# A change to a kernel

A Trainium2 kernel in Tile for eight cores. Each change is traced through the code before it is run; then its result is given, and at the end why.

## The inputs

From the reference program:

~~~python
kernel_name = 'mk_sandwich_d1_jaxref_r4_185ccd'
_drawn_inputs = setup_float32
def setup_float32(seed: int=0):
    np.random.seed(seed)
    _w = jnp.asarray
    def _L0_attn_setup():
        import jax, jax.numpy as jnp
        import numpy as np
        EMBED = 1024
        HEADS = 16
        HEAD_DIM = EMBED // HEADS
        ROT = 64
        B, S = (1, 512)
        MASK_VAL = -1000000000.0
        def _rotate_every_two(x):
            r = jnp.stack((x[..., 1::2], x[..., ::2]), axis=-1)
            return r.reshape(x.shape)
        def _fixed_pos_embedding(seq_len, rot_dim):
            inv_freq = 1.0 / 10000.0 ** (jnp.arange(0, rot_dim, 2, dtype=jnp.float32) / rot_dim)
            t = jnp.arange(seq_len, dtype=jnp.float32)
            sinusoid = jnp.einsum('i,j->ij', t, inv_freq)
            return (jnp.sin(sinusoid), jnp.cos(sinusoid))
        def _apply_rotary(x, sin, cos):
            sin = jnp.repeat(sin[None, :, None, :], 2, axis=3)
            cos = jnp.repeat(cos[None, :, None, :], 2, axis=3)
            return x * cos + _rotate_every_two(x) * sin
        key = jax.random.key(0)
        ks = jax.random.split(key, 5)
        sc = 0.02
        return {'hidden_states': jax.random.normal(ks[0], (B, S, EMBED), jnp.float32), 'Wq': jax.random.normal(ks[1], (EMBED, EMBED), jnp.float32) * sc, 'Wk': jax.random.normal(ks[2], (EMBED, EMBED), jnp.float32) * sc, 'Wv': jax.random.normal(ks[3], (EMBED, EMBED), jnp.float32) * sc, 'Wo': jax.random.normal(ks[4], (EMBED, EMBED), jnp.float32) * sc}
    _L0_attn_in = _L0_attn_setup()
    def _L0_ffn_setup():
        import jax, jax.numpy as jnp
        import numpy as np
        ALPHA = 32
        R = 16
        SCALING = ALPHA / R
        key = jax.random.key(0)
        k1, k2, k3, k4 = jax.random.split(key, 4)
        B_, S, D = (4, 512, 1024)
        H, r, O = (8, R, 1024)
        x = jax.random.normal(k1, (B_, S, D), dtype=jnp.float32)
        A = jax.random.normal(k2, (H, r, D), dtype=jnp.float32) * 0.02
        Bm = jax.random.normal(k3, (H, O, r), dtype=jnp.float32) * 0.02
        Wr = jax.random.normal(k4, (H, D), dtype=jnp.float32) * 0.02
        br = jnp.zeros((H,), dtype=jnp.float32)
        return {'x': x, 'A': A, 'B': Bm, 'Wr': Wr, 'br': br}
    _L0_ffn_in = _L0_ffn_setup()
    _d = {'L0_attn_hidden_states': _L0_attn_in['hidden_states'], 'L0_attn_Wq': _L0_attn_in['Wq'], 'L0_attn_Wk': _L0_attn_in['Wk'], 'L0_attn_Wv': _L0_attn_in['Wv'], 'L0_attn_Wo': _L0_attn_in['Wo'], 'L0_ffn_A': _L0_ffn_in['A'], 'L0_ffn_B': _L0_ffn_in['B'], 'L0_ffn_Wr': _L0_ffn_in['Wr'], 'L0_ffn_br': _L0_ffn_in['br']}
    _x0 = _d['L0_attn_hidden_states']
    _d['L0_attn_hidden_states'] = jax.random.normal(jax.random.fold_in(jax.random.key(0), 1), (4, 512, 1024), dtype=_x0.dtype)
    del _x0
    return _d
def setup_float32(seed=0):
    import zlib
    import numpy as np
    out = dict(_drawn_inputs(seed))
    spreads = {'L0_ffn_br': (0.0, 0.1)}
    factors = {}
    for name, (base, spread) in spreads.items():
        noise = np.random.default_rng([zlib.crc32(name.encode()), seed]).standard_normal(out[name].shape)
        drawn = base * np.exp(spread * noise) if base else spread * noise
        out[name] = jnp.asarray(drawn.astype(out[name].dtype))
    for name, factor in factors.items():
        out[name] = (out[name] * factor).astype(out[name].dtype)
    return out
def setup_inputs():
    return {k: jnp.asarray(v).astype(jnp.bfloat16) for k, v in setup_float32(0).items()}
~~~

## The kernel

This version passes the check below.

~~~python
import numpy as np
import ml_dtypes
from concourse import bass, mybir
from concourse.libnrt import (
    PhysicalAddress,
    get_dma_mask_from_physical,
    logical_to_physical_core_id,
)
ACT = mybir.ActivationFunctionType
OP = mybir.AluOpType
AX = mybir.AxisListType
ET = mybir.EngineType
BF = mybir.dt.bfloat16
F32 = mybir.dt.float32
EPS = 1e-5
NEG = -1.0e30
def input_shard_spec():
    return {
        "L0_attn_hidden_states": (("core_a", "core_b"), None, None),
        "L0_attn_Wq": (None, "hbm"),
        "L0_attn_Wk": (None, "hbm"),
        "L0_attn_Wv": (None, "hbm"),
    }
def _rope_table():
    inv = (1.0 / 10000.0 ** (np.arange(0, 64, 2, dtype=np.float32) / 64)).astype(np.float32)
    ang = np.arange(512, dtype=np.float32)[:, None] * inv[None, :]
    s, c = np.sin(ang), np.cos(ang)
    tab = np.zeros((128, 512), np.float32)
    for p in range(128):
        i = (p % 64) // 2
        tab[p] = (c[:, i] + s[:, i]) if p % 2 == 0 else (c[:, i] - s[:, i])
    return 0.25 * tab
def _consts():
    eye = np.eye(128, dtype=np.float32)
    basis = np.zeros((128, 128), np.float32)
    for i in range(0, 128, 2):
        basis[i, i] = basis[i, i + 1] = basis[i + 1, i] = 1.0
        basis[i + 1, i + 1] = -1.0
    r = np.arange(64)
    half = np.where(r[None, :] <= r[:, None], 0.0, NEG)
    lhs0, lhs1 = np.zeros((64, 128)), np.zeros((64, 128))
    lhs0[r, r] = 1.0
    lhs1[r[:63], 64 + r[:63]] = 1.0
    lhs1[63, 0:64] = 1.0
    rhs1 = half.copy()
    rhs1[63] = NEG
    low = np.tile(np.concatenate([lhs0, lhs1, half, rhs1], axis=1), (2, 1))
    return np.concatenate([eye, basis, low], axis=1).astype(ml_dtypes.bfloat16)
def _perm():
    eye = np.eye(128, dtype=np.float32)
    return np.concatenate([eye, np.roll(eye, 64, axis=1)], axis=0).astype(ml_dtypes.bfloat16)
def _pair():
    q = np.arange(128)
    same = np.where(q[:, None] % 64 == q[None, :] % 64, 1.0, 0.0)
    return np.stack([same / 2, np.eye(128) - same / 2, same / 1024], axis=1).astype(np.float32)
def _route(arm, rank):
    ph = logical_to_physical_core_id(arm.logical - arm.logical % 8 + rank, arm.node_id_4)
    return dict(
        pid=PhysicalAddress.from_phys(ph).pnc,
        routing_id=arm.pa.rid,
        dma_engine_mask=get_dma_mask_from_physical(arm.pa.phys, ph),
    )
def _engines(arm, src, dst):
    base = arm.logical - arm.logical % 8
    ps = logical_to_physical_core_id(base + src, arm.node_id_4)
    pd = logical_to_physical_core_id(base + dst, arm.node_id_4)
    return bin(get_dma_mask_from_physical(ps, pd)).count("1")
def kernel(tc, ins, outs):
    nc = tc.nc
    out = outs[0].ap().flatten_outer_dims()
    consts_d = nc.inline_tensor(_consts())
    rope_d = nc.inline_tensor(_rope_table())
    perm_d = nc.inline_tensor(_perm())
    pair_d = nc.inline_tensor(_pair())
    drams = dict(consts=consts_d, rope=rope_d, perm=perm_d, pair=pair_d)
    with (
        tc.sbuf_pool(name="w", bufs=1) as w,
        tc.sbuf_pool(name="wk", bufs=2) as wk,
        tc.sbuf_pool(name="sm", bufs=4) as sm,
        tc.psum_pool(name="ps", bufs=1) as ps,
    ):
        arecv = [w.tile([128, 4, 64], BF, name=f"arecv{t}") for t in range(4)]
        recv = [w.tile([128, 8, 512], BF, name=f"recv{t}") for t in range(4)]
        with tc.collective(
            replica_groups=[list(range(8))],
            shared_outs=[t[:] for t in arecv + recv],
            sems=8,
        ) as cc:
            _Kernel(tc, nc, ins, out, drams, w, wk, sm, ps, arecv, recv, cc).order()
class _Kernel:
    def __init__(self, tc, nc, ins, out, drams, w, wk, sm, ps, arecv, recv, cc):
        self.tc, self.nc, self.ins, self.out, self.d = tc, nc, ins, out, drams
        self.w, self.wk, self.sm, self.ps = w, wk, sm, ps
        self.arecv, self.recv, self.cc = arecv, recv, cc
    def load(self):
        nc, w, ins = self.nc, self.w, self.ins
        x = ins["L0_attn_hidden_states"]
        pid = nc.sync.partition_id()
        h = pid % 2
        self.xt = xt = w.tile([128, 4, 1024], BF, name="xt")
        self.cst = cst = w.tile([128, 5, 128], BF, name="cst")
        self.wv = w.tile([128, 8, 512], BF, name="wv")
        self.wkk = w.tile([128, 8, 512], BF, name="wkk")
        self.wq = w.tile([128, 8, 512], BF, name="wq")
        self.wo = w.tile([128, 8, 1024], BF, name="wo")
        self.rope = w.tile([128, 512], F32, name="rope")
        self.perm = w.tile([128, 128], BF, name="perm")
        self.pair = w.tile([128, 3, 128], F32, name="pair")
        self.xo = w.tile([128, 4, 512], BF, name="xo")
        self.bn = w.tile([128, 8, 128], BF, name="bn")
        self.an = w.tile([128, 1024], BF, name="an")
        self.wrn = w.tile([8, 1024], BF, name="wrn")
        self.brb = w.tile([128, 8], BF, name="brb")
        nc.scalar.preload_act_table_set("natural_log_exp_and_others")
        for t in range(2):
            nc.sync.dma_start(out=xt[:, t, :], in_=x[0, t * 128:(t + 1) * 128, :])
        nc.scalar.dma_start(out=cst[:], in_=self.d["consts"][:, :].rearrange("p (a c) -> p a c", a=5))
        v = ins["L0_attn_Wv"][:, :].rearrange("(k p) c -> p k c", p=128)
        for g in range(2):
            nc.sync.dma_start(out=self.wv[:, g * 4:(g + 1) * 4, :], in_=v[:, g * 4:(g + 1) * 4, :])
        for g in range(2):
            for tile, name in ((self.wkk, "L0_attn_Wk"), (self.wq, "L0_attn_Wq")):
                v = ins[name][:, :].rearrange("(k p) c -> p k c", p=128)
                nc.sync.dma_start(out=tile[:, :, g * 256:(g + 1) * 256], in_=v[:, :, g * 256:(g + 1) * 256])
            if g == 0:
                nc.sync.dma_start(out=self.rope[:], in_=self.d["rope"][:, :])
                for t in range(2, 4):
                    nc.sync.dma_start(out=xt[:, t, :], in_=x[0, t * 128:(t + 1) * 128, :])
        nc.sync.dma_start(out=self.an[:], in_=ins["L0_ffn_A"][:, :, :].rearrange("h r d -> (h r) d"))
        nc.sync.dma_start(out=self.wrn[:], in_=ins["L0_ffn_Wr"][:, :])
        nc.sync.dma_start(out=self.bn[:], in_=ins["L0_ffn_B"][:, :, :].rearrange("h (p i) r -> p h (i r)", p=128))
        nc.sync.dma_start(out=self.brb[:], in_=ins["L0_ffn_br"][:].unsqueeze(0).to_broadcast([128, 8]))
        nc.sync.dma_start(out=self.perm[:], in_=self.d["perm"][bass.ds(h * 128, 128), :])
        wod = ins["L0_attn_Wo"]
        for g in range(2):
            row = h * 512 if g == 0 else 512 - h * 512
            nc.sync.dma_start(
                out=self.wo[:, g * 4:(g + 1) * 4, :],
                in_=wod[bass.ds(row, 512), :].rearrange("(k p) c -> p k c", p=128),
            )
        nc.sync.dma_start(out=self.pair[:], in_=self.d["pair"][:, :, :])
        for t in range(4):
            for g in range(2):
                nc.sync.dma_start(out=self.xo[g * 64:(g + 1) * 64, t, :],
                                  in_=x[0, bass.ds(h * 64 + t * 128, 64), g * 512:(g + 1) * 512])
        self.ident, self.basis = cst[:, 0, :], cst[:, 1, :]
        self.eps = w.tile([128, 1], F32, name="eps")
        nc.gpsimd.memset(self.eps[:], EPS)
        self.vt = w.tile([128, 4, 512], BF, name="vt")
        self.xnT = w.tile([128, 8, 512], BF, name="xnT")
        self.kqT = w.tile([128, 4, 2, 512], BF, name="kqT")
    def bank(self, tag, shape, dt=F32, bufs=1):
        return self.ps.tile(shape, dt, name=tag, bufs=bufs)
    def wide(self, shape):
        self.turn += 1
        return self.bank("kq" if self.turn > 8 else ("kq", "y", "pp")[self.turn % 3], shape)
    def tr(self, shape):
        return self.ps.tile(shape, BF, name="tr")
    def rsqrt(self, v, eps=None):
        nc = self.nc
        lg = self.sm.tile([128, 1], F32, name="lg")
        nc.scalar.activation(lg[:], v, ACT.Ln, bias=self.eps[:] if eps is None else eps)
        rs = self.sm.tile([128, 1], F32, name="rs")
        nc.scalar.activation(rs[:], lg[:], ACT.Exp, scale=-0.5)
        return rs[:]
    def ln_stats(self, t):
        nc, sm, xt = self.nc, self.sm, self.xt
        st = sm.tile([128, 2, 6], F32, name="st")
        for g in range(2):
            nc.vector.bn_stats(st[:, g, :], xt[:, t, g * 512:(g + 1) * 512])
        mv = sm.tile([128, 2], F32, name="mv")
        nc.vector.bn_aggr(mv[:], st[:])
        r = self.rsqrt(mv[:, 1:2])
        xn = self.xn[t] = self.wk.tile([128, 1024], BF, name="xn", bufs=4)
        nc.vector.tensor_scalar(xn[:], xt[:, t, :], mv[:, 0:1], r, op0=OP.subtract, op1=OP.mult)
    def ln_flip(self, t):
        nc, xn = self.nc, self.xn[t]
        tr = self.bank("av" if t % 2 else "tr", [128, 8, 128], BF)
        for c in range(8):
            nc.tensor.transpose(tr[:, c, :], xn[:, c * 128:(c + 1) * 128], self.ident)
        nc.vector.tensor_copy(self.xnT[:, :, t * 128:(t + 1) * 128], tr[:])
    def vproj(self, t):
        nc = self.nc
        p = self.wide([128, 512])
        for c in range(8):
            nc.tensor.matmul(p[:], self.xnT[:, c, t * 128:(t + 1) * 128], self.wv[:, c, :], start=c == 0, stop=c == 7)
        nc.scalar.copy(self.vt[:, t, :], p[:])
    def kq_mm(self, j, u):
        nc = self.nc
        p = self.wide([128, 2, 256])
        for i, wt in enumerate((self.wkk, self.wq)):
            for c in range(8):
                nc.tensor.matmul(p[:, i, :], wt[:, c, j * 128:(j + 1) * 128], self.xnT[:, c, u * 256:(u + 1) * 256],
                                 start=c == 0, stop=c == 7)
        raw = self.wk.tile([128, 2, 256], BF, name="kqraw")
        nc.scalar.copy(raw[:], p[:])
        self.kqp[j, u] = p, raw
    def kq_rot(self, j, u):
        nc = self.nc
        p, raw = self.kqp.pop((j, u))
        nc.tensor.matmul(p[:].rearrange("p a b -> p (a b)"), self.basis, raw[:].rearrange("p a b -> p (a b)"),
                         start=True, stop=True)
        nc.vector.tensor_tensor(self.kqT[:, j, :, u * 256:(u + 1) * 256], p[:],
                                self.rope[:, u * 256:(u + 1) * 256].unsqueeze(1).to_broadcast([128, 2, 256]),
                                op=OP.mult)
    def scores(self, t, j):
        nc, kqT = self.nc, self.kqT
        if j == 0:
            self.ssum[t] = self.w.tile([128, 8], F32, name=f"ssum{t}")
        nk = 128 * (t + 1)
        s = [self.bank("s", [128, 512], bufs=3) for _ in range(2)]
        for e in range(2):
            r = slice(64 * e, 64 * e + 64)
            nc.tensor.matmul(s[e][:, 0:nk], kqT[r, j, 1, t * 128:(t + 1) * 128], kqT[r, j, 0, 0:nk],
                             start=True, stop=False, skip_group_check=True)
        for half in range(2):
            for e in range(2):
                r = slice(64 * e, 64 * e + 64)
                c0 = nk - 128 + 64 * half
                nc.tensor.matmul(s[e][:, c0:c0 + 64], self.cst[r, 2 + half, :],
                                 self.cst[r, 4, half * 64:(half + 1) * 64], start=False, stop=True,
                                 skip_group_check=True)
        p = self.wk.tile([128, 2, 512], BF, name="p", bufs=3)
        for e in range(2):
            nm = self.sm.tile([128, 1], F32, name="nm")
            nc.vector.tensor_reduce(nm[:], s[e][:, 0:nk], axis=AX.X, op=OP.max, negate=True)
            nc.scalar.activation(p[:, e, 0:nk], s[e][:, 0:nk], ACT.Exp, bias=nm[:],
                                 accum_out=self.ssum[t][:, 2 * j + e:2 * j + e + 1])
        self.probs[t, j] = p
    def flip(self, t, j):
        nc = self.nc
        p = self.probs.pop((t, j))
        tr = self.tr([128, 2, 4, 128])
        for e in range(2):
            for k in range(t + 1):
                nc.tensor.transpose(tr[:, e, k, :], p[:, e, k * 128:(k + 1) * 128], self.ident)
        pT = self.wk.tile([128, 2, 4, 128], BF, name="pT", bufs=3)
        if t > 1 and j % 2:
            nc.scalar.copy(pT[:, :, 0:t + 1, :], tr[:, :, 0:t + 1, :])
        else:
            nc.vector.tensor_copy(pT[:, :, 0:t + 1, :], tr[:, :, 0:t + 1, :])
        self.flips[t, j] = pT
    def values(self, t, j):
        nc = self.nc
        if j == 0:
            self.otok[t] = self.w.tile([128, 8, 64], BF, name=f"otok{t}")
        av = self.bank("av", [128, 2, 64])
        pT = self.flips.pop((t, j))
        for e in range(2):
            hd = 2 * j + e
            for k in range(t + 1):
                nc.tensor.matmul(av[:, e, :], pT[:, e, k, :], self.vt[:, k, hd * 64:(hd + 1) * 64],
                                 start=k == 0, stop=k == t, skip_group_check=True)
        rec = self.sm.tile([128, 2, 1], F32, name="rec")
        nc.vector.reciprocal(rec[:, :, 0], self.ssum[t][:, 2 * j:2 * j + 2])
        nc.vector.tensor_tensor(self.otok[t][:, 2 * j:2 * j + 2, :], av[:], rec[:].to_broadcast([128, 2, 64]),
                                op=OP.mult)
    def attn_close(self, t):
        nc, w = self.nc, self.w
        otok = self.otok[t]
        ot = otok[:].rearrange("p h d -> p (h d)")
        p = self.ps.tile([128, 4, 128], F32, name="tr")
        for c in range(4):
            nc.tensor.matmul(p[:, c, :], ot[:, c * 128:(c + 1) * 128], self.perm[:], start=True, stop=True,
                             skip_group_check=True)
        asend = w.tile([128, 4, 64], BF, name=f"asend{t}")
        aown = w.tile([128, 4, 64], BF, name=f"aown{t}")
        nc.vector.tensor_copy(asend[:], p[:, :, 64:128])
        nc.scalar.copy(aown[:], p[:, :, 0:64])
        return asend, aown
    def row_means(self):
        nc, w = self.nc, self.w
        self.amu = []
        for n, src in ((128, self.an), (8, self.wrn)):
            part = w.tile([n, 512], F32, name=f"apart{n}")
            nc.gpsimd.tensor_tensor(part[:], src[:, 0:512], src[:, 512:1024], op=OP.add)
            m = 256
            while m:
                nc.gpsimd.tensor_tensor(part[:, 0:m], part[:, 0:m], part[:, m:2 * m], op=OP.add)
                m //= 2
            self.amu.append(part[:, 0:1])
        self.bp = w.tile([128, 8, 8, 16], BF, name="bp")
        nc.gpsimd.tensor_copy(self.bp[:], self.bn[:].rearrange("p h (i r) -> p i h r", i=8))
    def prepare(self):
        nc, w = self.nc, self.w
        self.aw = aw = w.tile([128, 8, 136], BF, name="aw")
        self.bm = bm = w.tile([128, 1024], BF, name="bm")
        bp = self.bp
        for n, src, total in ((128, self.an, self.amu[0]), (8, self.wrn, self.amu[1])):
            mu = w.tile([n, 1], F32, name=f"amu{n}")
            nc.vector.tensor_scalar(mu[:], total, 1.0 / 1024.0, None, op0=OP.mult)
            nc.vector.tensor_scalar(src[:], src[:], mu[:], None, op0=OP.subtract)
        yield
        for n, src, col in ((128, self.an, 0), (8, self.wrn, 128)):
            tr = self.tr([128, 8, n])
            for c in range(8):
                nc.tensor.transpose(tr[:, c, :], src[:, c * 128:(c + 1) * 128], self.ident[0:n, 0:n])
            nc.vector.tensor_copy(aw[:, :, col:col + n], tr[:])
            yield
        mv = w.tile([128, 4, 2], F32, name="xomv")
        for t in range(4):
            st = self.sm.tile([128, 1, 6], F32, name="sto")
            nc.vector.bn_stats(st[:, 0, :], self.xo[:, t, :])
            nc.vector.bn_aggr(mv[:, t, :], st[:])
        yield
        p = self.bank("pp", [128, 8])
        nc.tensor.matmul(p[:], self.pair[:, 0, :], mv[:].rearrange("p a b -> p (a b)"), start=True, stop=True)
        self.mx = w.tile([128, 8], F32, name="mx")
        nc.vector.tensor_copy(self.mx[:], p[:])
        tr = self.tr([128, 8, 128])
        for i in range(8):
            nc.tensor.transpose(tr[:, i, :], bp[:, i, :, :].rearrange("p h r -> p (h r)"), self.ident)
        bsum = w.tile([128, 1], F32, name="bsum")
        braw = w.tile([128, 8, 128], BF, name="braw")
        nc.scalar.activation(braw[:], tr[:], ACT.Copy, accum_out=bsum[:])
        bmu = w.tile([128, 1], F32, name="bmu")
        nc.vector.tensor_scalar(bmu[:], bsum[:], 1.0 / 1024.0, None, op0=OP.mult)
        nc.vector.tensor_scalar(bm[:].rearrange("q (p i) -> q i p", i=8), braw[:], bmu[:], None, op0=OP.subtract)
        yield
        yield
        tr = self.tr([128, 8, 128])
        for c in range(8):
            nc.tensor.transpose(tr[:, c, :], bm[:, c * 128:(c + 1) * 128], self.ident)
        bT = w.tile([128, 8, 128], BF, name="bT")
        nc.vector.tensor_copy(bT[:], tr[:])
        yield
        g = self.bank("pp", [128, 128])
        for c in range(8):
            nc.tensor.matmul(g[:], bT[:, c, :], bT[:, c, :], start=c == 0, stop=c == 7)
        self.gram = w.tile([128, 2, 128], BF, name="gram")
        nc.vector.tensor_scalar(self.gram[:, 0, :], g[:], 1.0 / 1024.0, None, op0=OP.mult)
        nc.vector.scalar_tensor_tensor(self.gram[:, 1, :], g[:], 1.0 / 1024.0, self.gram[:, 0, :], op0=OP.mult,
                                       op1=OP.subtract)
    def post(self, t, aown):
        nc, sm, wk = self.nc, self.sm, self.wk
        yt, pt = (("y", "pp"), ("y", "pp"), ("kq", "s"), ("s", "s"))[t]
        nb = 3 if yt == "s" else 1
        y = self.bank(yt, [128, 512], bufs=nb)[:]
        pp = self.bank(pt, [128, 512], bufs=3 if pt == "s" else 1)[:]
        for c in range(8):
            src = aown if c < 4 else self.arecv[t]
            for g in range(2):
                nc.tensor.matmul(y[g * 64:(g + 1) * 64, :], src[:, c % 4, :], self.wo[:, c, g * 512:(g + 1) * 512],
                                 start=c == 0, stop=c == 7, skip_group_check=True)
        yield
        st = sm.tile([128, 1, 6], F32, name="sto")
        nc.vector.bn_stats(st[:, 0, :], y)
        mv = sm.tile([128, 2], F32, name="mv")
        nc.vector.bn_aggr(mv[:], st[:])
        nc.tensor.matmul(pp[:, 0:2], self.pair[:, 0, :], mv[:], start=True, stop=True, skip_group_check=True)
        nc.tensor.matmul(pp[:, 2:3], self.pair[:, 1, :], mv[:, 0:1], start=True, stop=True, skip_group_check=True)
        yield
        md = sm.tile([128, 3], F32, name="md")
        nc.vector.tensor_copy(md[:], pp[:, 0:3])
        v1 = sm.tile([128, 1], F32, name="v1")
        nc.vector.scalar_tensor_tensor(v1[:], md[:, 2:3], md[:, 2:3], md[:, 1:2], op0=OP.mult, op1=OP.add)
        r1 = self.rsqrt(v1[:])
        x1 = wk.tile([128, 512], BF, name="x1")
        nc.vector.scalar_tensor_tensor(x1[:], y, r1, self.xo[:, t, :], op0=OP.mult, op1=OP.add)
        m1 = sm.tile([128, 1], F32, name="m1")
        nc.vector.scalar_tensor_tensor(m1[:], md[:, 0:1], r1, self.mx[:, 2 * t:2 * t + 1], op0=OP.mult, op1=OP.add)
        tr = self.bank(yt, [128, 4, 128], BF, nb)
        for c in range(4):
            nc.tensor.transpose(tr[:, c, :], x1[:, c * 128:(c + 1) * 128], self.ident)
        x1T = wk.tile([128, 4, 128], BF, name="x1T")
        nc.vector.tensor_copy(x1T[:], tr[:])
        yield
        sq = sm.tile([128, 1], F32, name="sq")
        junk = wk.tile([128, 512], BF, name="junk2")
        nc.scalar.activation(junk[:], x1[:], ACT.Square, scale=-1.0, bias=m1[:], accum_out=sq[:])
        nc.tensor.matmul(pp[:, 4:5], self.pair[:, 2, :], sq[:], start=True, stop=True, skip_group_check=True)
        r2 = self.rsqrt(pp[:, 4:5])
        w2 = sm.tile([128, 1], F32, name="w2")
        nc.vector.tensor_scalar(w2[:], pp[:, 4:5], EPS, EPS / 256.0, op0=OP.add, op1=OP.mult)
        xc = wk.tile([128, 512], BF, name="xc")
        nc.vector.tensor_scalar(xc[:], x1[:], m1[:], self.mx[:, 2 * t:2 * t + 1], op0=OP.subtract, op1=OP.add)
        lw = pp[:, 8:144]
        for c in range(8):
            for dup in range(2):
                nc.tensor.matmul(lw[dup * 64:(dup + 1) * 64, :], x1T[:, c % 4, (c // 4) * 64:(c // 4 + 1) * 64],
                                 self.aw[:, c, :], start=c == 0, stop=c == 7, skip_group_check=True)
        z = sm.tile([128, 8], F32, name="z")
        nc.vector.scalar_tensor_tensor(z[:], lw[:, 128:136], r2, self.brb[:], op0=OP.mult, op1=OP.add)
        nz = sm.tile([128, 1], F32, name="nz")
        nc.vector.tensor_reduce(nz[:], z[:], axis=AX.X, op=OP.max, negate=True)
        ez = sm.tile([128, 8, 1], F32, name="ez")
        sz = sm.tile([128, 1], F32, name="sz")
        nc.scalar.activation(ez[:, :, 0], z[:], ACT.Exp, bias=nz[:], accum_out=sz[:])
        lo = wk.tile([128, 8, 16], BF, name="lo")
        nc.vector.tensor_tensor(lo[:], lw[:, 0:128].rearrange("p (h r) -> p h r", h=8),
                                ez[:].to_broadcast([128, 8, 16]), op=OP.mult)
        lof = lo[:].rearrange("p h r -> p (h r)")
        e3 = sm.tile([128, 1], F32, name="e3")
        nc.gpsimd.tensor_scalar(e3[:], sz[:], sz[:], w2[:], op0=OP.mult, op1=OP.mult)
        yield
        trl = self.bank(yt, [128, 128], BF, nb)
        nc.tensor.transpose(trl[:], lof, self.ident)
        loT = wk.tile([128, 128], BF, name="loT")
        nc.vector.tensor_copy(loT[:], trl[:])
        yield
        u = pp[:, 144:272]
        for i in range(2):
            nc.tensor.matmul(u, loT[:], self.gram[:, i, :], start=i == 0, stop=i == 1, skip_group_check=True)
        f = self.bank(yt, [128, 512], bufs=nb)[:]
        for g in range(2):
            nc.tensor.matmul(f[g * 64:(g + 1) * 64, :], loT[:, g * 64:(g + 1) * 64], self.bm[:, g * 512:(g + 1) * 512],
                             start=True, stop=True, skip_group_check=True)
        junk = wk.tile([128, 128], F32, name="junk3")
        q = sm.tile([128, 1], F32, name="q")
        nc.vector.tensor_tensor_reduce(junk[:], u, lof, 1.0, 0.0, OP.mult, OP.add, q[:])
        r3 = self.rsqrt(q[:], e3[:])
        nc.vector.scalar_tensor_tensor(self.recv[t][:, 0, :], f, r3, xc[:], op0=OP.mult, op1=OP.add)
    def exchange(self, xt=None, asend=None, gts=()):
        nc, cc = self.nc, self.cc
        outv = self.out.rearrange("(b t h k) c -> t k b h c", b=4, t=4, h=2)
        for arm in self.tc.SwitchCoreId([ET.Pool, ET.SP, ET.Activation] if gts else [ET.Pool]):
            r = arm.logical % 8
            if asend is not None:
                cc.remote_dma(self.arecv[xt][:], asend[:], remote_sem=cc.sems[xt], **_route(arm, r ^ 1))
                cc.wait_inc(cc.sems[xt], _engines(arm, r ^ 1, r), acquire=[self.arecv[xt][:]])
            for gt in gts:
                rv = self.recv[gt]
                if r:
                    cc.remote_dma(rv[:, r, :], rv[:, 0, :], remote_sem=cc.sems[4 + gt], **_route(arm, 0))
                    continue
                cc.wait_inc(cc.sems[4 + gt], sum(_engines(arm, q, 0) for q in range(1, 8)), acquire=[rv[:, 1:8, :]])
                for n in range(4):
                    g, hh = n // 2, n % 2
                    eng = nc.scalar if g and gt == 3 else nc.sync
                    eng.dma_start(out=outv[gt, :, :, hh, g * 512:(g + 1) * 512],
                                  in_=rv[g * 64:(g + 1) * 64, hh::2, :])
    def warm(self, n, tag="tr"):
        if not n:
            return
        d = self.bank(tag, [128, 512], bufs=3 if tag == "s" else 1)
        for _ in range(n):
            self.nc.tensor.matmul(d[:], self.dummy[:, 0:128], self.dummy[:], start=True, stop=True,
                                  skip_group_check=True)
    def order(self):
        self.kqp, self.probs, self.flips, self.ssum, self.otok, self.alive, self.posts = {}, {}, {}, {}, {}, [], []
        self.turn, self.xn = 0, {}
        self.dummy = self.w.tile([128, 512], BF, name="dummy")
        self.nc.vector.memset(self.dummy[:], 0.0)
        self.load()
        with self.tc.manual_schedule(engines={ET.PE, ET.Activation}):
            self.first()
        self.rest()
    def first(self):
        self.warm(11, "s")
        for t in range(2):
            self.ln_stats(t)
        self.ln_flip(0)
        self.warm(3, "s")
        self.ln_flip(1)
        for t in range(2):
            self.vproj(t)
        self.kq_mm(0, 0)
        for t in range(2, 4):
            self.ln_stats(t)
        self.kq_mm(1, 0)
        self.kq_rot(0, 0)
        self.kq_mm(2, 0)
        self.kq_rot(1, 0)
        self.row_means()
        for n in range(7):
            self.step(n)
    def advance(self):
        for g in list(self.posts):
            if next(g, self) is self:
                self.posts.remove(g)
    def rest(self):
        for n in range(7, 19):
            self.step(n)
        with self.tc.manual_schedule(engines={ET.PE}):
            while len(self.posts) > 1:
                self.advance()
                self.warm(1)
            self.exchange(gts=[2])
            while self.posts:
                self.advance()
                self.warm(2)
        self.exchange(gts=[3])
    def fill(self, n):
        if n in (1, 2):
            self.ln_flip(n + 1)
            if n == 1:
                self.kq_rot(3, 0)
            self.vproj(n + 1)
        kq = {0: (3, 0), 3: (0, 1), 5: (1, 1), 7: (2, 1), 9: (3, 1)}.get(n)
        if kq:
            self.kq_mm(*kq)
        rot = {0: (2, 0), 4: (0, 1), 6: (1, 1), 8: (2, 1), 10: (3, 1)}.get(n)
        if rot:
            self.kq_rot(*rot)
        if n == 4:
            self.posts.append(self.prepare())
        for _ in range(1 if n < 5 or n > 14 else 2):
            self.advance()
    def step(self, n):
        its = [(0, 0), (0, 1), (0, 2), (0, 3), (1, 0), (1, 1), (1, 2), (1, 3), (2, 0), (2, 1), (3, 0), (2, 2), (2, 3),
               (3, 1), (3, 2), (3, 3)]
        if n < 16:
            self.scores(*its[n])
        if 2 <= n < 18:
            self.flip(*its[n - 2])
        self.fill(n)
        if n >= 3:
            t, j = its[n - 3]
            self.values(t, j)
            if j == 3:
                asend, aown = self.attn_close(t)
                self.exchange(t, asend, [t - 2] if t >= 2 else [])
                self.alive.append((t, aown))
        if self.alive and (not self.posts or self.alive[0][0] >= 2):
            self.posts.append(self.post(*self.alive.pop(0)))
~~~

## The check

Each version is built for the chip and then run in the instruction-level simulator with its race detector on. The run must end, and the outputs must be finite and agree with the reference within bounds. A version can fail by a data race, a semaphore race, a deadlock, NaN or inf, wrong values, a read of memory that it has not written, or a refusal by the build. The simulator fills memory that was never written with NaN and refuses most reads of bytes that still belong to an earlier tile. Tile gives a tile its slot at its first write; tiles of one tag take their slots in the order in which the code first writes them, while other ready work may be reordered; a deadlock over slots is found when the kernel is built.

## Change 1, to the kernel above

~~~diff
--- before.py
+++ after.py
@@ -52,7 +52,7 @@
 def _pair():
     q = np.arange(128)
     same = np.where(q[:, None] % 64 == q[None, :] % 64, 1.0, 0.0)
-    return np.stack([same / 2, np.eye(128) - same / 2, same / 1024], axis=1).astype(np.float32)
+    return np.stack([same / 2, same / 1024], axis=1).astype(np.float32)
 def _route(arm, rank):
     ph = logical_to_physical_core_id(arm.logical - arm.logical % 8 + rank, arm.node_id_4)
     return dict(
@@ -105,7 +105,7 @@
         self.wo = w.tile([128, 8, 1024], BF, name="wo")
         self.rope = w.tile([128, 512], F32, name="rope")
         self.perm = w.tile([128, 128], BF, name="perm")
-        self.pair = w.tile([128, 3, 128], F32, name="pair")
+        self.pair = w.tile([128, 2, 128], F32, name="pair")
         self.xo = w.tile([128, 4, 512], BF, name="xo")
         self.bn = w.tile([128, 8, 128], BF, name="bn")
         self.an = w.tile([128, 1024], BF, name="an")
@@ -259,7 +259,7 @@
         nc, w = self.nc, self.w
         otok = self.otok[t]
         ot = otok[:].rearrange("p h d -> p (h d)")
-        p = self.ps.tile([128, 4, 128], F32, name="tr")
+        p = self.bank(("y", "kq", "y", "tr")[t], [128, 4, 128])
         for c in range(4):
             nc.tensor.matmul(p[:, c, :], ot[:, c * 128:(c + 1) * 128], self.perm[:], start=True, stop=True,
                              skip_group_check=True)
@@ -268,61 +268,79 @@
         nc.vector.tensor_copy(asend[:], p[:, :, 64:128])
         nc.scalar.copy(aown[:], p[:, :, 0:64])
         return asend, aown
-    def row_means(self):
+    def row_sums(self):
         nc, w = self.nc, self.w
-        self.amu = []
-        for n, src in ((128, self.an), (8, self.wrn)):
-            part = w.tile([n, 512], F32, name=f"apart{n}")
-            nc.gpsimd.tensor_tensor(part[:], src[:, 0:512], src[:, 512:1024], op=OP.add)
+        self.wsum = w.tile([128, 8, 1], F32, name="wsum")
+        self.asum = w.tile([128, 1, 1], F32, name="asum")
+        self.rsum = w.tile([8, 1, 1], F32, name="rsum")
+        for n, r, src, dst in ((128, 1, self.an[:].unsqueeze(1), self.asum[:]),
+                               (8, 1, self.wrn[:].unsqueeze(1), self.rsum[:]),
+                               (128, 4, self.wo[:, 4:8, :], self.wsum[:, 4:8, :])):
+            part = self.wk.tile([n, r, 512], F32, name=f"part{n}{r}", bufs=1)
+            nc.gpsimd.tensor_tensor(part[:], src[:, :, 0:512], src[:, :, 512:1024], op=OP.add)
             m = 256
             while m:
-                nc.gpsimd.tensor_tensor(part[:, 0:m], part[:, 0:m], part[:, m:2 * m], op=OP.add)
+                nc.gpsimd.tensor_tensor(dst if m == 1 else part[:, :, 0:m], part[:, :, 0:m], part[:, :, m:2 * m],
+                                        op=OP.add)
                 m //= 2
-            self.amu.append(part[:, 0:1])
-        self.bp = w.tile([128, 8, 8, 16], BF, name="bp")
-        nc.gpsimd.tensor_copy(self.bp[:], self.bn[:].rearrange("p h (i r) -> p i h r", i=8))
+            if n == 8:
+                self.bp = w.tile([128, 8, 8, 16], BF, name="bp")
+                nc.gpsimd.tensor_copy(self.bp[:], self.bn[:].rearrange("p h (i r) -> p i h r", i=8))
+    def wo_sum(self, c):
+        junk = self.wk.tile([128, 1024], BF, name="junk")
+        self.nc.scalar.activation(junk[:], self.wo[:, c, :], ACT.Copy, accum_out=self.wsum[:, c, :])
+    def center(self, n, src, total):
+        nc = self.nc
+        mu = self.w.tile([n, 1], F32, name=f"amu{n}")
+        nc.vector.tensor_scalar(mu[:], total, 1.0 / 1024.0, None, op0=OP.mult)
+        nc.vector.tensor_scalar(src[:], src[:], mu[:], None, op0=OP.subtract)
     def prepare(self):
         nc, w = self.nc, self.w
         self.aw = aw = w.tile([128, 8, 136], BF, name="aw")
         self.bm = bm = w.tile([128, 1024], BF, name="bm")
-        bp = self.bp
-        for n, src, total in ((128, self.an, self.amu[0]), (8, self.wrn, self.amu[1])):
-            mu = w.tile([n, 1], F32, name=f"amu{n}")
-            nc.vector.tensor_scalar(mu[:], total, 1.0 / 1024.0, None, op0=OP.mult)
-            nc.vector.tensor_scalar(src[:], src[:], mu[:], None, op0=OP.subtract)
-        yield
-        for n, src, col in ((128, self.an, 0), (8, self.wrn, 128)):
-            tr = self.tr([128, 8, n])
-            for c in range(8):
-                nc.tensor.transpose(tr[:, c, :], src[:, c * 128:(c + 1) * 128], self.ident[0:n, 0:n])
-            nc.vector.tensor_copy(aw[:, :, col:col + n], tr[:])
-            yield
         mv = w.tile([128, 4, 2], F32, name="xomv")
-        for t in range(4):
+        def stats(t):
             st = self.sm.tile([128, 1, 6], F32, name="sto")
             nc.vector.bn_stats(st[:, 0, :], self.xo[:, t, :])
             nc.vector.bn_aggr(mv[:, t, :], st[:])
-        yield
-        p = self.bank("pp", [128, 8])
-        nc.tensor.matmul(p[:], self.pair[:, 0, :], mv[:].rearrange("p a b -> p (a b)"), start=True, stop=True)
-        self.mx = w.tile([128, 8], F32, name="mx")
-        nc.vector.tensor_copy(self.mx[:], p[:])
-        tr = self.tr([128, 8, 128])
+        self.center(128, self.an, self.asum[:, 0, :])
+        yield
+        tr = self.bank("y", [128, 8, 128], BF)
+        for c in range(8):
+            nc.tensor.transpose(tr[:, c, :], self.an[:, c * 128:(c + 1) * 128], self.ident)
+        nc.vector.tensor_copy(aw[:, :, 0:128], tr[:])
+        self.wo_sum(0)
+        yield
+        self.center(8, self.wrn, self.rsum[:, 0, :])
+        tr = self.bank("pp", [128, 8, 128], BF)
         for i in range(8):
-            nc.tensor.transpose(tr[:, i, :], bp[:, i, :, :].rearrange("p h r -> p (h r)"), self.ident)
+            nc.tensor.transpose(tr[:, i, :], self.bp[:, i, :, :].rearrange("p h r -> p (h r)"), self.ident)
         bsum = w.tile([128, 1], F32, name="bsum")
         braw = w.tile([128, 8, 128], BF, name="braw")
         nc.scalar.activation(braw[:], tr[:], ACT.Copy, accum_out=bsum[:])
+        stats(0)
+        yield
+        tr = self.bank("y", [128, 8, 8], BF)
+        for c in range(8):
+            nc.tensor.transpose(tr[:, c, :], self.wrn[:, c * 128:(c + 1) * 128], self.ident[0:8, 0:8])
+        nc.vector.tensor_copy(aw[:, :, 128:136], tr[:])
+        self.wo_sum(1)
+        yield
         bmu = w.tile([128, 1], F32, name="bmu")
         nc.vector.tensor_scalar(bmu[:], bsum[:], 1.0 / 1024.0, None, op0=OP.mult)
         nc.vector.tensor_scalar(bm[:].rearrange("q (p i) -> q i p", i=8), braw[:], bmu[:], None, op0=OP.subtract)
         yield
-        yield
-        tr = self.tr([128, 8, 128])
+        self.wo_sum(2)
+        stats(1)
+        yield
+        tr = self.bank("y", [128, 8, 128], BF)
         for c in range(8):
             nc.tensor.transpose(tr[:, c, :], bm[:, c * 128:(c + 1) * 128], self.ident)
         bT = w.tile([128, 8, 128], BF, name="bT")
         nc.vector.tensor_copy(bT[:], tr[:])
+        yield
+        self.wo_sum(3)
+        stats(2)
         yield
         g = self.bank("pp", [128, 128])
         for c in range(8):
@@ -331,54 +349,69 @@
         nc.vector.tensor_scalar(self.gram[:, 0, :], g[:], 1.0 / 1024.0, None, op0=OP.mult)
         nc.vector.scalar_tensor_tensor(self.gram[:, 1, :], g[:], 1.0 / 1024.0, self.gram[:, 0, :], op0=OP.mult,
                                        op1=OP.subtract)
+        stats(3)
+        yield
+        self.wb = w.tile([128, 8, 2], BF, name="wb")
+        nc.vector.tensor_scalar(self.wb[:, :, 0:1], self.wsum[:], -1.0 / 1024.0, None, op0=OP.mult)
+        nc.vector.scalar_tensor_tensor(self.wb[:, :, 1:2], self.wsum[:], -1.0 / 1024.0, self.wb[:, :, 0:1],
+                                       op0=OP.mult, op1=OP.subtract)
+        p = self.bank("pp", [128, 8])
+        nc.tensor.matmul(p[:], self.pair[:, 0, :], mv[:].rearrange("p a b -> p (a b)"), start=True, stop=True)
+        self.nmx = w.tile([128, 8], F32, name="nmx")
+        nc.vector.tensor_scalar(self.nmx[:], p[:], -1.0, None, op0=OP.mult)
     def post(self, t, aown):
         nc, sm, wk = self.nc, self.sm, self.wk
-        yt, pt = (("y", "pp"), ("y", "pp"), ("kq", "s"), ("s", "s"))[t]
+        yt, pt = (("y", "pp"), ("kq", "pp"), ("y", "s"), ("s", "s"))[t]
         nb = 3 if yt == "s" else 1
         y = self.bank(yt, [128, 512], bufs=nb)[:]
-        pp = self.bank(pt, [128, 512], bufs=3 if pt == "s" else 1)[:]
-        for c in range(8):
-            src = aown if c < 4 else self.arecv[t]
+        for c in range(8):
+            if c == 4:
+                yield
+                yield
+                pp = self.bank(pt, [128, 512], bufs=3 if pt == "s" else 1)[:]
+                for k in range(8):
+                    for g in range(2):
+                        nc.tensor.matmul(pp[g * 64:(g + 1) * 64, 0:2], (aown if k < 4 else self.arecv[t])[:, k % 4, :],
+                                         self.wb[:, k, :], start=k == 0, stop=k == 7, skip_group_check=True)
             for g in range(2):
-                nc.tensor.matmul(y[g * 64:(g + 1) * 64, :], src[:, c % 4, :], self.wo[:, c, g * 512:(g + 1) * 512],
-                                 start=c == 0, stop=c == 7, skip_group_check=True)
-        yield
-        st = sm.tile([128, 1, 6], F32, name="sto")
-        nc.vector.bn_stats(st[:, 0, :], y)
-        mv = sm.tile([128, 2], F32, name="mv")
-        nc.vector.bn_aggr(mv[:], st[:])
-        nc.tensor.matmul(pp[:, 0:2], self.pair[:, 0, :], mv[:], start=True, stop=True, skip_group_check=True)
-        nc.tensor.matmul(pp[:, 2:3], self.pair[:, 1, :], mv[:, 0:1], start=True, stop=True, skip_group_check=True)
-        yield
-        md = sm.tile([128, 3], F32, name="md")
-        nc.vector.tensor_copy(md[:], pp[:, 0:3])
-        v1 = sm.tile([128, 1], F32, name="v1")
-        nc.vector.scalar_tensor_tensor(v1[:], md[:, 2:3], md[:, 2:3], md[:, 1:2], op0=OP.mult, op1=OP.add)
-        r1 = self.rsqrt(v1[:])
+                nc.tensor.matmul(y[g * 64:(g + 1) * 64, :], (aown if c < 4 else self.arecv[t])[:, c % 4, :],
+                                 self.wo[:, c, g * 512:(g + 1) * 512], start=c == 0, stop=c == 7,
+                                 skip_group_check=True)
+        nmy = sm.tile([128, 1], F32, name="nmy")
+        nc.vector.tensor_reduce(nmy[:], pp[:, 0:2], axis=AX.X, op=OP.add)
+        yield
+        sq = sm.tile([128, 1], F32, name="sq")
+        junk = wk.tile([128, 512], BF, name="junk2")
+        nc.scalar.activation(junk[:], y, ACT.Square, bias=nmy[:], accum_out=sq[:])
+        yield
+        nc.tensor.matmul(pp[:, 4:5], self.pair[:, 1, :], sq[:], start=True, stop=True, skip_group_check=True)
+        r1 = self.rsqrt(pp[:, 4:5])
+        yield
         x1 = wk.tile([128, 512], BF, name="x1")
         nc.vector.scalar_tensor_tensor(x1[:], y, r1, self.xo[:, t, :], op0=OP.mult, op1=OP.add)
         m1 = sm.tile([128, 1], F32, name="m1")
-        nc.vector.scalar_tensor_tensor(m1[:], md[:, 0:1], r1, self.mx[:, 2 * t:2 * t + 1], op0=OP.mult, op1=OP.add)
+        nc.vector.scalar_tensor_tensor(m1[:], nmy[:], r1, self.nmx[:, 2 * t:2 * t + 1], op0=OP.mult, op1=OP.add)
+        yield
         tr = self.bank(yt, [128, 4, 128], BF, nb)
         for c in range(4):
             nc.tensor.transpose(tr[:, c, :], x1[:, c * 128:(c + 1) * 128], self.ident)
+        sq = sm.tile([128, 1], F32, name="sq")
+        junk = wk.tile([128, 512], BF, name="junk2")
+        nc.scalar.activation(junk[:], x1[:], ACT.Square, bias=m1[:], accum_out=sq[:])
         x1T = wk.tile([128, 4, 128], BF, name="x1T")
         nc.vector.tensor_copy(x1T[:], tr[:])
         yield
-        sq = sm.tile([128, 1], F32, name="sq")
-        junk = wk.tile([128, 512], BF, name="junk2")
-        nc.scalar.activation(junk[:], x1[:], ACT.Square, scale=-1.0, bias=m1[:], accum_out=sq[:])
-        nc.tensor.matmul(pp[:, 4:5], self.pair[:, 2, :], sq[:], start=True, stop=True, skip_group_check=True)
-        r2 = self.rsqrt(pp[:, 4:5])
-        w2 = sm.tile([128, 1], F32, name="w2")
-        nc.vector.tensor_scalar(w2[:], pp[:, 4:5], EPS, EPS / 256.0, op0=OP.add, op1=OP.mult)
         xc = wk.tile([128, 512], BF, name="xc")
-        nc.vector.tensor_scalar(xc[:], x1[:], m1[:], self.mx[:, 2 * t:2 * t + 1], op0=OP.subtract, op1=OP.add)
+        nc.vector.tensor_scalar(xc[:], x1[:], m1[:], self.nmx[:, 2 * t:2 * t + 1], op0=OP.add, op1=OP.subtract)
+        yield
+        nc.tensor.matmul(pp[:, 6:7], self.pair[:, 1, :], sq[:], start=True, stop=True, skip_group_check=True)
+        r2 = self.rsqrt(pp[:, 6:7])
         lw = pp[:, 8:144]
         for c in range(8):
             for dup in range(2):
                 nc.tensor.matmul(lw[dup * 64:(dup + 1) * 64, :], x1T[:, c % 4, (c // 4) * 64:(c // 4 + 1) * 64],
                                  self.aw[:, c, :], start=c == 0, stop=c == 7, skip_group_check=True)
+        yield
         z = sm.tile([128, 8], F32, name="z")
         nc.vector.scalar_tensor_tensor(z[:], lw[:, 128:136], r2, self.brb[:], op0=OP.mult, op1=OP.add)
         nz = sm.tile([128, 1], F32, name="nz")
@@ -386,6 +419,9 @@
         ez = sm.tile([128, 8, 1], F32, name="ez")
         sz = sm.tile([128, 1], F32, name="sz")
         nc.scalar.activation(ez[:, :, 0], z[:], ACT.Exp, bias=nz[:], accum_out=sz[:])
+        w2 = sm.tile([128, 1], F32, name="w2")
+        nc.vector.tensor_scalar(w2[:], pp[:, 6:7], EPS, EPS / 256.0, op0=OP.add, op1=OP.mult)
+        yield
         lo = wk.tile([128, 8, 16], BF, name="lo")
         nc.vector.tensor_tensor(lo[:], lw[:, 0:128].rearrange("p (h r) -> p h r", h=8),
                                 ez[:].to_broadcast([128, 8, 16]), op=OP.mult)
@@ -409,11 +445,12 @@
         q = sm.tile([128, 1], F32, name="q")
         nc.vector.tensor_tensor_reduce(junk[:], u, lof, 1.0, 0.0, OP.mult, OP.add, q[:])
         r3 = self.rsqrt(q[:], e3[:])
+        yield
         nc.vector.scalar_tensor_tensor(self.recv[t][:, 0, :], f, r3, xc[:], op0=OP.mult, op1=OP.add)
     def exchange(self, xt=None, asend=None, gts=()):
         nc, cc = self.nc, self.cc
         outv = self.out.rearrange("(b t h k) c -> t k b h c", b=4, t=4, h=2)
-        for arm in self.tc.SwitchCoreId([ET.Pool, ET.SP, ET.Activation] if gts else [ET.Pool]):
+        for arm in self.tc.SwitchCoreId([ET.Pool] + ([ET.SP] if gts else []) + ([ET.Activation] if 3 in gts else [])):
             r = arm.logical % 8
             if asend is not None:
                 cc.remote_dma(self.arecv[xt][:], asend[:], remote_sem=cc.sems[xt], **_route(arm, r ^ 1))
@@ -437,14 +474,17 @@
             self.nc.tensor.matmul(d[:], self.dummy[:, 0:128], self.dummy[:], start=True, stop=True,
                                   skip_group_check=True)
     def order(self):
-        self.kqp, self.probs, self.flips, self.ssum, self.otok, self.alive, self.posts = {}, {}, {}, {}, {}, [], []
+        self.kqp, self.probs, self.flips, self.ssum, self.otok, self.aown, self.posts = {}, {}, {}, {}, {}, {}, []
+        self.closing = None
         self.turn, self.xn = 0, {}
         self.dummy = self.w.tile([128, 512], BF, name="dummy")
         self.nc.vector.memset(self.dummy[:], 0.0)
         self.load()
-        with self.tc.manual_schedule(engines={ET.PE, ET.Activation}):
+        with self.tc.manual_schedule(engines={ET.PE, ET.Activation, ET.DVE}):
             self.first()
-        self.rest()
+            for n in range(19):
+                self.step(n)
+            self.tail()
     def first(self):
         self.warm(11, "s")
         for t in range(2):
@@ -461,24 +501,19 @@
         self.kq_rot(0, 0)
         self.kq_mm(2, 0)
         self.kq_rot(1, 0)
-        self.row_means()
-        for n in range(7):
-            self.step(n)
+        self.row_sums()
     def advance(self):
         for g in list(self.posts):
             if next(g, self) is self:
                 self.posts.remove(g)
-    def rest(self):
-        for n in range(7, 19):
-            self.step(n)
-        with self.tc.manual_schedule(engines={ET.PE}):
-            while len(self.posts) > 1:
-                self.advance()
-                self.warm(1)
-            self.exchange(gts=[2])
-            while self.posts:
-                self.advance()
-                self.warm(2)
+    def tail(self):
+        while len(self.posts) > 1:
+            self.advance()
+            self.warm(1)
+        self.exchange(gts=[2])
+        while self.posts:
+            self.advance()
+            self.warm(1)
         self.exchange(gts=[3])
     def fill(self, n):
         if n in (1, 2):
@@ -486,30 +521,38 @@
             if n == 1:
                 self.kq_rot(3, 0)
             self.vproj(n + 1)
-        kq = {0: (3, 0), 3: (0, 1), 5: (1, 1), 7: (2, 1), 9: (3, 1)}.get(n)
+        rot = {0: (2, 0), 4: (0, 1), 5: (1, 1), 6: (2, 1), 8: (3, 1)}.get(n)
+        if rot:
+            self.kq_rot(*rot)
+        kq = {0: (3, 0), 3: (0, 1), 4: (1, 1), 5: (2, 1), 7: (3, 1)}.get(n)
         if kq:
             self.kq_mm(*kq)
-        rot = {0: (2, 0), 4: (0, 1), 6: (1, 1), 8: (2, 1), 10: (3, 1)}.get(n)
-        if rot:
-            self.kq_rot(*rot)
-        if n == 4:
+        if n == 3:
             self.posts.append(self.prepare())
-        for _ in range(1 if n < 5 or n > 14 else 2):
-            self.advance()
     def step(self, n):
         its = [(0, 0), (0, 1), (0, 2), (0, 3), (1, 0), (1, 1), (1, 2), (1, 3), (2, 0), (2, 1), (3, 0), (2, 2), (2, 3),
                (3, 1), (3, 2), (3, 3)]
         if n < 16:
             self.scores(*its[n])
+        if self.closing is not None:
+            self.close(self.closing)
+            self.closing = None
+        start = {7: 0, 12: 1, 17: 2}.get(n)
+        if start is not None:
+            self.posts.append(self.post(start, self.aown[start]))
         if 2 <= n < 18:
             self.flip(*its[n - 2])
         self.fill(n)
+        self.advance()
         if n >= 3:
             t, j = its[n - 3]
             self.values(t, j)
             if j == 3:
-                asend, aown = self.attn_close(t)
-                self.exchange(t, asend, [t - 2] if t >= 2 else [])
-                self.alive.append((t, aown))
-        if self.alive and (not self.posts or self.alive[0][0] >= 2):
-            self.posts.append(self.post(*self.alive.pop(0)))
+                self.closing = t
+        if n == 18:
+            self.close(3)
+            self.posts.append(self.post(3, self.aown[3]))
+        self.advance()
+    def close(self, t):
+        asend, self.aown[t] = self.attn_close(t)
+        self.exchange(t, asend, [t - 2] if t >= 2 else [])
~~~

### Trace

1. The diff in order.
 - `_pair` and `self.pair`: three planes become two, `same/2` and `same/1024`.
 - `attn_close`: its bank tag becomes `("y","kq","y","tr")[t]`.
 - `row_means` becomes `row_sums`, writing `asum`, `rsum` and `wsum[:,4:8]`. New are `wo_sum` and `center`.
 - `prepare`: recut into segments, using tags y and pp, and writing `wb` and `nmx`.
 - `post`: tags `(y,pp),(kq,pp),(y,s),(s,s)`. The mean comes from `wb` matmuls, the variance from Square, and there are many more yields, one of them before the `recv` write.
 - `exchange`: the engine list of the switch shrinks.
 - `order`: manual order now also covers DVE and the whole run. `fill` no longer advances.
 - `step`: advances twice, delays the closes of t=0, 1 and 2 by one step, and starts posts at fixed n.

2. Pair indices. The remaining uses are `self.pair[:, 0, :]` in `prepare` and `self.pair[:, 1, :]` twice in `post`. Plane 1 is now `same/1024`, which the Square sums need: two partitions of 512 columns each. The constant and the tile are both [128,2,128].

3. Row sums. For n=128, r=1 the part is [128,1,512]; m runs 256 down to 1 and the last add writes `dst`, [128,1,1]. For `wo` the part is [128,4,512] and the destination `wsum[:,4:8,:]`. `wo_sum(0..3)` writes columns 0 to 3. All operands are in SBUF, so GpSimd is legal here. `wb` reads all eight columns in the last `prepare` segment, after `wo_sum(3)` two segments earlier.

4. Prepare's timetable. It is appended in `fill(3)`, and every step calls `self.advance()` twice, once after `fill` and once at the end. Its ten segments therefore run at 3m, 3e, 4m, 4e, 5m, 5e, 6m, 6e, 7m, 7e (m is the middle call, e the end call). `wb` and `nmx` come at 7e. Post 0 starts at 7m with only its first four c; it reads `wb` in its third segment at 8m. `nmx` is read later still.

5. Can manual DVE order deadlock on early bank slots? `wide` uses y, pp, kq, y, pp, kq, y, pp for turns 1 to 8, then kq. At n=4, `kq_rot(0,1)` precedes `kq_mm(1,1)`; at n=5, rot(1,1) precedes mm(2,1); rot(2,1) at n=6 frees kq before mm(3,1) at n=7; rot(3,1) at n=8 ends it. The score tiles of t=2 begin at n=8, when rot(0,1) is long past; (2,3) at n=12 follows rot(3,1). No cycle, and every kqT half is written first.

6. Post segments, counted by their yields: c 0–3 | empty | `pp`, `wb` matmuls, c 4–7, `nmy` | Square | `r1` | `x1`, `m1` | transposes | `xc` | `r2`, `lw` | `z`, `ez`, `w2` | `lo`, `e3` | `trl` | `u`, `f`, `r3` | `recv`. That is 14, with 13 yields. The yields after `e3` and after `loT` are unchanged from the old code.

7. Bank hand-over between posts. Post 0 runs 7m to 13e and post 1 runs from 12m. Post 1 takes pp in its third segment, at 13m; post 0 does its last pp read, `u`, in segment 13, also at 13m, and precedes it in `self.posts`. Close(1) at n=11 uses kq after rot(3,1) at n=8 and is evacuated before post 1's kq at 12m. Close(2) at n=16 uses y after post 0 ended at 13e. Post 2 takes y at 17m.

8. Tag s at the end: post 2's pp at 18m, then post 3's y and pp. Post 3's transpose tile needs a fourth, but its y is last read by `x1` in the segment before, so one of the three slots is free. This closes on slots coming from a free pool.

9. PSUM flags. The y group stays open across segments while the pp `wb` group starts in another bank. The Trainium skill's page on PSUM says that a starting matmul clears the bits of its whole bank in the quadrants that it writes; in pp, columns 0:2, 4:5, 6:7 and 8:144 are finished groups before the next starts, and data is kept. No partial sum is lost.

10. Exchanges: is each `recv[gt]` written before it is sent? `close(t)` calls `self.exchange(t, asend, [t - 2] if t >= 2 else [])`. Close(2) falls at n=16 and sends `recv[0]`, written at 13e. That order holds.
 Close(3) is called in `if n == 18: self.close(3)`, before the final `self.advance()` of step 18, and sends `recv[1]`. Post 1 is appended at n=12, so segments 1 and 2 run at n=12, 3 and 4 at 13, 5 and 6 at 14, 7 and 8 at 15, 9 and 10 at 16, 11 and 12 at 17, 13 at 18m and 14 at 18e. Segment 14 holds the only local write: `nc.vector.scalar_tensor_tensor(self.recv[t][:, 0, :], f, r3, xc[:], ...)`.
 So `cc.remote_dma(rv[:, r, :], rv[:, 0, :], ...)` for gt=1 stands in the code before that write.

11. Could the dependency tracking still turn this round? Dependencies follow the order of the code: a read before a write makes the later write wait for the read. On ranks 1 to 7 the DMA has no earlier producer for `recv[1][:, 0, :]`, and the DVE write is held behind it. On rank 0, `eng.dma_start(..., in_=rv[g*64:(g+1)*64, hh::2, :])` with hh=0 also includes slot 0, again before the write. No later exchange sends gt=1: the tail sends [2] and [3] only. Nothing corrects the data.

12. The tail: `while len(self.posts) > 1` ends once post 2 is finished, so gts=[2] follows its write; gts=[3] follows post 3. These close.

13. Weighing. The one fault found is certain on every schedule: `recv[1][:, 0, :]` is sent, and on rank 0 stored, before post 1's fourteenth segment writes it. Those bytes were never written before, so the expected first failure is a read of unwritten memory, at build or in simulation. If that read were only carried along, NaN in the output would be the symptom.

Verdict before the run: it reads memory that it has not written, or goes out of bounds (chance of passing: 4 in 100).

### Result

The version read memory that it had not written, or went out of bounds.

~~~text
concourse.bass_interp.WorkerFailure: Worker process crashed during simulation: 3 (exit code 1), 7 (exit code 1), 8 (exit code 1)
Worker 3 raised RuntimeError: Attempt to read data for sbuf tensor recv1_115 (id: 11) accessed memory that's uninitialized
(The other workers' errors are in this exception's `raised`, and on stderr.)
~~~

## Trying a fix

Step 10 found this. Worker 3's `recv1_115` is `recv[1]`, sent by `self.close(3)` in step 18 before the last `self.advance()` writes its slot 0. A repair must put that write first; starting post 1 earlier would contend for `pp`. Exchanges of 0, 2 and 3 hold.

~~~diff
--- before.py
+++ after.py
@@ -550,8 +550,8 @@
             if j == 3:
                 self.closing = t
+        self.advance()
         if n == 18:
             self.close(3)
             self.posts.append(self.post(3, self.aown[3]))
-        self.advance()
     def close(self, t):
         asend, self.aown[t] = self.attn_close(t)
~~~

Post 1's fourteenth segment now precedes `close(3)`, so the send and rank 0's store depend on its write. Post 3 begins in the tail, one segment later, and still finds two posts in the list. Tag `s` needs at most three slots: two `pp` tiles and one `y` or successor; `tr` is free for `close(3)`. The remaining risk is a numerical or race fault that the early crash hid. Chance of passing: 86 in 100.

The patched version passed the check.

The run confirms that segment 14 of post 1 before `close(3)` cures the fault; the patched version was not run on a chip. It gives up post 3's first segment inside step 18, and the closing copies of t=3 now stand behind post 1's last and post 2's fourth segment. A separate send of gt=1 at the start of `tail` would keep `close(3)` early. An earlier start of post 1, with its contention over `pp`, was not tried.

## Why change 1 failed

The rule comes from the code and from Tile's dependency tracking, which follows traced accesses: a read placed before a write is not made to wait for it.

In the starting kernel `post` had six segments, and post 1 finished at n=14, four steps before the same send at n=18.

A chip would be harmed (not run): stale SBUF would go out, rank 0 would store its own stale slot, and nothing sends `recv[1]` again.

The trace in hindsight. Step 10 decided it, and its count of segments and its "only local write" hold, as does step 11's "No later exchange sends gt=1".

Step 13 left "at build or in simulation" open; the message places the failure in simulation. The patched version keeps prepare's timetable, the bank tags and the pair planes of steps 2 to 9, so a simulator pass covers them there. For step 8 it covers a shifted order: post 3's first segment moves from the end call of step 18 into the tail. It settles nothing about the chip. Step 12's two tail sends are unchanged in the patched version.

To carry over. When a change adds yields to a generator, or moves its start, its advances or a send of its result, recount the step and the call at which its last segment runs, and check that every read of its result, a send included, is still traced after that write.
